# A change to a kernel

A Trainium2 kernel in raw Bass for eight cores. Each change is traced through the code before it is run; then its result is given, and at the end why.

## The inputs

From the reference program:

~~~python
kernel_name = 'mk_adj_preln_d1_adj_r2_325dd4'
~~~

The reference program's inputs, by name, type and shape, before any split over the cores:

~~~text
x: float32 [128, 120, 512]
adj: float32 [120, 120]
L0_gnn_W1: float32 [512, 128]
L0_gnn_b1: float32 [128]
L0_gnn_W2: float32 [128, 512]
L0_gnn_b2: float32 [512]
L0_gnn_g_w: float32 [128, 120]
L0_gnn_g_b: float32 [128]
L0_gnn_th_w: float32 [128, 120]
L0_gnn_th_b: float32 [128]
L0_gnn_ph_w: float32 [128, 120]
L0_gnn_ph_b: float32 [128]
L0_gnn_wo_w: float32 [120, 128]
L0_gnn_wo_b: float32 [120]
L0_gnn_bn_gamma: float32 [120]
L0_gnn_bn_beta: float32 [120]
L0_gnn_bn_mean: float32 [120]
L0_gnn_bn_var: float32 [120]
~~~

## The kernel

This version passes the check below. Parts that the changes do not touch are left out, as marked.

~~~python
from contextlib import ExitStack
import numpy as np
import concourse.bass as bass
from concourse import mybir
from concourse.alu_op_type import AluOpType as ALU
F32, F32R = mybir.dt.float32, mybir.dt.float32r
ACT = mybir.ActivationFunctionType
AX = mybir.AxisListType.X
P = 128
N, D, HID, CORES = 120, 512, 128, 8
BATCH = 128 // CORES
N1 = N + 1
DC = D // P
HALF = D // 2
STEPS = N - 2
# ... lines 16 to 24 stand in the diff
REFINE, LEAF_REFINE = (1, 3), 2
RUN = 15
RUNS = N // RUN
EPS = 2.0 ** -24
LN_EPS = 1e-5
BN_EPS = 1e-5
def shape_constants():
    p = np.arange(P)[:, None]
    n = np.arange(N)[None, :]
    parts = {
# ... lines 35 to 37 left out
        "last": np.broadcast_to(p == N - 1, (P, P)),
        "index": np.broadcast_to(n, (P, N)),
        "row": p,
        "frac": np.broadcast_to(np.arange(1, TRIED_MOST + 1)[None, :], (P, TRIED_MOST)),
# ... lines 42 to 52 left out
        self.engine, self.sem, self.n = engine, sem, 0
    def mark(self, ins):
        self.n += 1
        ins.then_inc(self.sem, 1)
    def wait(self, back=0):
        if self.n > back:
            self.engine.wait_ge(self.sem, self.n - back)
    def link(self, ins):
        self.mark(ins)
        self.wait()
# ... lines 63 to 66 left out
def gnn_block(nc, x, adj, W1, b1, W2, b2, g_w, g_b, th_w, th_b, ph_w, ph_b, wo_w, wo_b,
              bn_gamma, bn_beta, bn_mean, bn_var, consts, out):
    _, at = shape_constants()
    with ExitStack() as ctx:
        def sb(name, *shape):
            return ctx.enter_context(nc.sbuf_tensor(name, list(shape), F32))
        def sbr(name, *shape):
            return ctx.enter_context(nc.sbuf_tensor(name, list(shape), F32R))
        def sem(name):
            return ctx.enter_context(nc.semaphore(name))
        bank = [ctx.enter_context(nc.psum_tensor(f"bank{i}", [P, 512], F32)) for i in range(8)]
# ... lines 78 to 104 left out
        LQ = sb("LQ", P, 2 * N)
        F = sb("F", P, 3 * (STEPS + 2) + 1)
        RXS = sb("RXS", P, 2, N)
        RPS = sb("RPS", P, 2, N)
        yv = sb("yv", P, STEPS)
        sq = sb("sq", P, STEPS)
        SG = sb("SG", P, STEPS)
        SB = sb("SB", P, STEPS)
        v1 = sb("v1", P, STEPS)
        rv = sb("rv", P, STEPS)
        nw = sb("nw", P, STEPS)
# ... lines 116 to 122 stand in the diff
        q2 = sb("q2", P, STEPS)
        k2 = sb("k2", P, STEPS)
        qg = sb("qg", P, STEPS)
        TR = sb("TR", 1, 2 * N + 1)
        T = sb("T", P, 2 * N + 1)
        QT = sb("QT", P, N)
        V = sb("V", P, STEPS)
        VL = sb("VL", P, STEPS)
        dg = sb("dg", P, 4)
        PW = sb("PW", P, 2, STEPS)
# ... lines 133 to 138 left out
        lf = sb("lf", 1, 512)
        LR = sb("LR", 1, 2 * LEAF + 1)
        REC = sb("REC", 1, SWEEPS + 2, 32)
        RS = sb("RS", P, 32)
        RW = sb("RW", 1, 6, SWEEPS + 1)
        nF = sb("nF", 1, SWEEPS)
        PO = sb("PO", P, 2, SWEEPS)
        PB = sb("PB", P, 3, SWEEPS + 1)
        PK = sb("PK", P, 6, SWEEPS + 1)
# ... lines 148 to 163 left out
        PP = sb("PP", P, RUN + 1, 2 * RUNS)
        rP = sb("rP", P, RUN + 1, 2 * RUNS)
# ... lines 166 to 211 left out
        s_setv = sem("setup_on_dve")
        s_bn = sem("batch_norm_ready")
        s_w1 = sem("first_weights_scaled")
        s_x = sem("x_ready")
        s_dx = sem("x_dots")
        s_sq = sem("norm_ready")
        s_ax = sem("x_products")
        s_y = sem("y_ready")
        s_dy = sem("y_dots")
        s_rr = sem("pivot_dot")
# ... lines 222 to 228 stand in the diff
        s_pg = sem("p_ready")
        s_qg = sem("q_ready")
        s_row = sem("update_rows")
        s_xrow = sem("update_x_rows")
        s_rx = sem("x_rows_copied")
        s_Aq = sem("matrix_half_updated")
        s_A = sem("matrix_updated")
        s_end = sem("first_entry")
        s_T = sem("tridiagonal_row_ready_and_spread")
        s_V = sem("reflectors_ready")
        s_G = sem("reflector_dots")
        s_L = sem("reflector_factor_ready")
        s_pw = sem("power_product")
        s_pc = sem("power_copied")
        s_Q = sem("transform_ready")
        s_lw = sem("leaf_square_ready")
# ... lines 245 to 250 stand in the diff
        s_lb = sem("leaf_entry_ready")
        s_lt = sem("leaf_row_ready_and_spread")
        s_rd = sem("sweeps_done")
        s_rec = sem("sweeps_turned")
        s_lp = sem("sweeps_joined_on_dve")
        s_lq = sem("sweeps_joined_on_pe")
        s_tb = sem("leaf_results_turned_and_spread")
        s_lam = sem("largest_eigenvalue_spread")
        s_ind = sem("shifts_compared")
        s_cs = sem("shifts_counted")
# ... lines 261 to 298 left out
        s_pt = sem("probs_upper_ready")
        s_ptl = sem("probs_lower_ready")
        s_fa = sem("out_in_final_sum")
        s_fin = sem("final_product")
        s_res = sem("result_ready")
        s_xr = [sem("residual_loaded_0"), sem("residual_loaded_1")]
        s_st = [sem("stored_0"), sem("stored_1")]
        WEIGHTS = 16
        POOL0 = 4
# ... lines 308 to 314 stand in the diff
            sp.dma_start(C[:, :], consts).then_inc(s_adj, 16)
            for i, v in enumerate((bn_gamma, bn_beta, bn_mean, bn_var, wo_b)):
                sp.dma_start(bn[0:N, i:i + 1], column(v, N)).then_inc(s_w, 16)
            sp.dma_start(b1_col[:, :], column(b1, HID)).then_inc(s_w, 16)
            for t, w, b in ((gwb, g_w, g_b), (thb, th_w, th_b), (phb, ph_w, ph_b)):
                sp.dma_start(t[:, 0:N], w).then_inc(s_w, 16)
                sp.dma_start(t[:, N:N1], column(b, HID)).then_inc(s_w, 16)
            sp.dma_start(wo_sb[0:N, :], wo_w).then_inc(s_w, 16)
            sp.dma_start(w1_sb[:, :, :], W1.rearrange("(c p) h -> p c h", p=P)).then_inc(s_w, 16)
# ... lines 324 to 335 left out
            sp.dma_start(RS[0:SWEEPS, :], REC[0:1, 1:SWEEPS + 1, :]).then_inc(s_rec, 16)
# ... lines 337 to 353 left out
        def _(dve):
# ... lines 355 to 367 left out
            for zeros in (TR[:, :], XB[:, :, :], LR[:, :], REC[:, :, :], RW[:, :, :], PK[:, :, :], lf[:, :], SB[:, :], F[:, :]):
# ... lines 369 to 371 left out
            unit = F[:, 2:2 + 3 * (STEPS + 1)].rearrange("p (k g) -> p k g", g=3)[0:N, :, 0]
# ... lines 373 to 390 left out
            A1 = LQ[0:N, 0:N]
            ch.link(STT(out=A1, in0=A1, scalar=0.5, in1=ident[0:N, 0:N], op0=ALU.mult, op1=ALU.subtract))
            ch.wait()
            dve.tensor_copy(F[0:N - 1, 3:4], A1[0:N - 1, N - 1:N]).then_inc(s_x, 1)
            DX, AX_ = bank[3], bank[7]
            y1, xy, r11 = bank[4][:, 0:STEPS], bank[4][:, 128:128 + STEPS], bank[5][:, 0:STEPS]
            def x_(k, n):
                return F[0:n, 3 * k + 3:3 * k + 4]
# ... lines 399 to 403 left out
            def by_shift(v, n, tried):
                return v.unsqueeze(2).broadcast_to([P, n, tried])
            def by_row(v, n, tried):
                return v.unsqueeze(1).broadcast_to([P, n, tried])
            def bisect(call, n, a, e, an):
# ... lines 409 to 425 left out
                def counts(tried):
                    Q, r0, r1 = shifted(Qs, n, tried), rq[:, 0, 0:tried], rq[:, 1, 0:tried]
                    ch.link(TT(Q, by_shift(a, n, tried), by_row(sg[:, 0:tried], n, tried), ALU.subtract))
                    for i in range(1, h):
# ... lines 430 to 434 left out
                        ch.mark(dve.reciprocal(r0, Q[:, i - 1, :]))
                        if pair:
                            if i > 1:
                                ch.wait(back=1)
                            ch.mark(dve.reciprocal(r1, Q[:, j + 1, :]))
# ... lines 440 to 447 left out
                    ch.link(dve.reciprocal(r1, Q[:, h, :]))
                    ch.link(STT(out=Q[:, h - 1, :], in0=r1, scalar=nE2[:, h:h + 1],
                                in1=Q[:, h - 1, :], op0=ALU.mult, op1=ALU.add))
                    ch.link(TS(Q, Q, 0.0, None, ALU.is_lt))
# ... lines 452 to 480 left out
            def round_whole(n, a):
# ... lines 482 to 491 left out
                for i in range(1, n):
                    j = n - 1 - i
                    ch.wait(back=1)
                    ch.mark(dve.reciprocal(r0, Q[:, i - 1, :]))
                    ch.wait(back=1)
                    ch.mark(dve.reciprocal(r1, B[:, j + 1, :]))
# ... lines 498 to 504 left out
                ch.link(TS(K_, Q, 0.0, None, ALU.is_lt))
# ... lines 506 to 520 left out
                ch.mark(dve.reciprocal(ev[:, 4, 0:n - 1], dn[:, 0:n - 1]))
                ch.mark(dve.reciprocal(ev[:, 3, 1:n], up[:, 1:n]))
# ... lines 523 to 531 left out
            def factors(a):
                ch.mark(TS(DD[:, 0, :], a, lam, None, ALU.subtract))
                ch.mark(TS(DD[:, 1, :], a[:, ::-1], lam, None, ALU.subtract))
                def at_(t, i):
                    return t.rearrange("p g (b i) -> p (g b) i", i=RUN)[:, :, i].unsqueeze(2).broadcast_to([P, 2 * RUNS, 2])
# ... lines 537 to 546 left out
                    ch.mark(TT(ZZ[:, i + 2, :, :], zt[:, :, :], zs_[:, i % 2, :, :], ALU.add))
                ch.wait()
                ends = ZZ[:, RUN:RUN + 2, :, :].rearrange("p i (g b) v -> p i g b v", g=2)
                ch.link(dve.reciprocal(rr[:, :], ends[:, 0, :, 0, 0]))
                ch.link(STT(out=RR[:, :, 1], in0=rr[:, :], scalar=1e30, in1=ends[:, 1, :, 0, 0], op0=ALU.min, op1=ALU.mult))
                for b in range(1, RUNS - 1):
                    ch.link(TT(ry[:, 0, :, :], ends[:, :, :, b, 0], RR[:, :, b].unsqueeze(1).broadcast_to([P, 2, 2]), ALU.mult))
                    ch.link(TT(ry[:, 1, :, :], ry[:, 0, :, :], ends[:, :, :, b, 1], ALU.add))
                    ch.link(dve.reciprocal(rr[:, :], ry[:, 1, 0, :]))
                    ch.link(STT(out=RR[:, :, b + 1], in0=rr[:, :], scalar=1e30, in1=ry[:, 1, 1, :], op0=ALU.min, op1=ALU.mult))
                by_run = RR[:, :, :].rearrange("p g b -> p (g b)").unsqueeze(1).broadcast_to([P, RUN + 1, 2 * RUNS])
                ch.link(TT(PP[:, :, :], ZZ[:, 1:RUN + 2, :, 0], by_run, ALU.mult))
                ch.link(STT(out=PP[:, :, :], in0=PP[:, :, :], scalar=0.0, in1=ZZ[:, 1:RUN + 2, :, 1], op0=ALU.add, op1=ALU.add))
                ch.link(dve.reciprocal(rP[:, :, :], PP[:, :, :]))
                def side(t, g, lo_):
                    return t[:, lo_:lo_ + RUN, g * RUNS:(g + 1) * RUNS].rearrange("p i b -> p b i")
                def run_view(v):
                    return v.rearrange("p (b i) -> p b i", i=RUN)
                up, dn, ru, rd = (ev[:, i, 0:N] for i in range(1, 5))
                for g, q, r in ((0, dn, rd), (1, up[:, ::-1], ru[:, ::-1])):
                    ch.mark(STT(out=run_view(q), in0=side(rP, g, 0), scalar=1e25, in1=side(PP, g, 1), op0=ALU.min, op1=ALU.mult))
                    ch.mark(STT(out=run_view(r), in0=side(rP, g, 1), scalar=1e25, in1=side(PP, g, 0), op0=ALU.min, op1=ALU.mult))
            def twisted(n, e, an, refine, al, ends_too):
                _, up, dn, ru, rd, z = (ev[:, i, 0:n] for i in range(6))
                ch.wait()
                gam, oh2 = ev[:, 6, 0:n], ev[:, 7, 0:n]
                cum = ev[:, 6, 1:n + 1]
                gs, yt, yb, Pd, Pu = (XB[:, i, 0:n] for i in range(5))
                FD, FU = XB[:, 5, 1:n + 1], XB[:, 6, 0:n]
                if ends_too:
                    ch.mark(dve.reciprocal(rd[:, n - 1:n], dn[:, n - 1:n]))
                    ch.mark(dve.reciprocal(ru[:, 0:1], up[:, 0:1]))
                ch.link(TT(gam, dn, up, ALU.add))
                ch.link(TT(gs, gam, al, ALU.subtract))
                ch.link(absolute(gam, gs))
                ch.link(dve.tensor_reduce(t0, gam, AX, ALU.min))
                ch.link(TS(oh2, gam, t0, None, ALU.is_le))
# ... lines 584 to 624 left out
                    ch.wait(back=1)
                    ch.mark(TT(new, up, gs, ALU.subtract))
                    ch.wait()
                    ch.link(TT(new, new, dn, ALU.add))
                al = ev[:, 0, 0:n]
                ch.mark(TT(al, z, z, ALU.mult))
                ch.mark(dve.tensor_tensor_reduce(gs, z, zs[1], 1.0, 0.0, ALU.mult, ALU.add, bi[:, 11:12]))
                ch.wait(back=1)
                ch.link(dve.tensor_reduce(t0, al, AX, ALU.add))
                ch.mark(TT(t1, t1, bi[:, 11:12], ALU.mult))
# ... lines 635 to 644 stand in the diff
            def wide(v):
                return v.broadcast_to([1, LEAF])
            def o_(s):
                return REC[:, s + 1, 0:LEAF]
            def L_(s):
                return REC[:, s + 1, 16:16 + LEAF]
            done_at = {}
            def did(name, ins):
                lc.mark(ins)
                done_at[name] = lc.n
# ... lines 655 to 661 stand in the diff
                    did("S", dot2(L, S, Lk, X2, init=1e-37))
# ... lines 663 to 694 stand in the diff
                    after("e2")
                    did("rE", dve.reciprocal(rE, e2))
                elif name == "dlt":
                    after("t3", "rE")
                    STT(out=dlt, in0=t3, scalar=0.5, in1=rE, op0=ALU.mult, op1=ALU.mult).then_inc(s_lw, 1)
                elif name == "den":
                    dve.wait_ge(s_lr, s + 1)
                    did("den", STT(out=den, in0=root, scalar=sd, in1=dlt, op0=ALU.mult, op1=ALU.add))
                elif name == "rden":
                    after("den")
                    did("rden", dve.reciprocal(rden, den))
                elif name == "ns":
                    after("rden")
                    STT(out=ns, in0=rden, scalar=e2, in1=dp, op0=ALU.mult, op1=ALU.subtract).then_inc(s_ns, 1)
                elif name == "o":
                    dve.wait_ge(s_ns, s + 1)
                    did("o", TS(o, o_was, ns, 1e-8, ALU.add, ALU.add))
                elif name == "o2":
                    after("o")
                    did("o2", TT(o2, o, o, ALU.mult))
                elif name == "rc2":
                    after("o2")
# ... lines 717 to 737 stand in the diff
                for name in SCHEDULE[half_][i].split():
                    t = s - 1 if name in LATE and half_ == 0 else s
                    if 0 <= t < SWEEPS and k >= LEAF_AT:
                        leaf_step(name, t)
            def leaf_begin():
                ROW = LR[0:1, :]
                ch.mark(TT(ROW[:, 1:LEAF], SB[0:1, 0:LEAF - 1], SB[0:1, 0:LEAF - 1], ALU.mult))
                ch.mark(dve.tensor_copy(ROW[:, LEAF + 1:2 * LEAF + 1], SG[0:1, 0:LEAF]))
                ch.wait(back=1)
                ch.link(TT(ROW[:, 1:LEAF], ROW[:, 1:LEAF], xy[0:1, 0:LEAF - 1], ALU.mult))
# ... lines 748 to 761 left out
                ch.link(dve.reciprocal(t1, t0))
# ... lines 763 to 765 left out
                ch.link(dve.tensor_copy(lf[:, 0:48].rearrange("o (g i) -> o g i", g=3)[:, :, 0:LEAF],
                                        bank[2][0:1, 64:112].rearrange("o (g i) -> o g i", g=3)[:, :, 0:LEAF]))
                ch.link(dve.tensor_reduce(lmin, LAM, AX, ALU.min))
                ch.mark(dve.tensor_copy(base, lmin))
                ch.link(TS(LAM, LAM, lmin, None, ALU.subtract))
# ... lines 771 to 773 left out
                did("S", dve.tensor_reduce(S, L0, AX, ALU.add))
            lc = Chain(dve, s_leaf)
            for k in range(STEPS):
                m = N - 1 - k
                c, n = slice(k, k + 1), m - 1
                if k == LEAF_AT:
                    leaf_begin()
                leaf_part(k, 0)
                dve.wait_ge(s_sq, k + 1)
                ch.mark(TS(sgh[0:m], DX[0:m, 2:3], 0.0, 0.5, ALU.is_lt, ALU.subtract))
# ... lines 784 to 786 left out
                if k > 0:
                    ch.mark(STT(out=av[0:m], in0=x_(k - 1, m), scalar=DX[0:m, 1:2], in1=AX_[0:m, 0:1],
                                op0=ALU.mult, op1=ALU.subtract, reverse1=True))
# ... lines 790 to 792 left out
                ch.mark(STT(out=SG[0:m, c], in0=sq[0:m, c], scalar=1e-9, in1=sgh[0:m], op0=ALU.max, op1=ALU.mult))
                leaf_part(k, 1)
                if k > 0:
                    ch.wait(back=1)
                    STT(out=yv[0:m, c], in0=qg[0:m, k - 1:k], scalar=DX[0:m, 0:1], in1=av[0:m],
                        op0=ALU.mult, op1=ALU.subtract, reverse1=True).then_inc(s_y, 1)
# ... lines 799 to 801 left out
                ch.mark(TT(v1[0:m, c], DX[0:m, 2:3], SG[0:m, c], ALU.subtract))
                dve.reciprocal(SB[0:m, c], SG[0:m, c]).then_inc(s_sb, 1)
                leaf_part(k, 2)
                ch.wait()
                dve.reciprocal(rv[0:m, c], v1[0:m, c]).then_inc(s_rv, 1)
                leaf_part(k, 3)
                dve.wait_ge(s_sb, k + 1)
                dve.wait_ge(s_y, k + 1)
                ch.mark(TT(um[0:m], yv[0:m, c], SB[0:m, c], ALU.mult))
                dve.wait_ge(s_rv, k + 1)
                leaf_part(k, 4)
# ... lines 813 to 815 left out
                ch.mark(TT(dm[0:n], cols[0:n, c] if k > 0 else A1[0:n, n:n + 1], um[0:n], ALU.subtract))
                leaf_part(k, 5)
                dve.wait_ge(s_dy, k + 1)
                ch.mark(STT(out=nw[0:m, c], in0=SB[0:m, c], scalar=xy[0:m, c], in1=y1[0:m, c],
                            op0=ALU.mult, op1=ALU.subtract))
                ch.wait(back=1)
                TT(F[0:n, 3 * k + 4:3 * k + 5], dm[0:n], rv[0:n, c], ALU.mult).then_inc(s_pg, 1)
                leaf_part(k, 6)
                ch.wait()
                dve.wait_ge(s_xms, k + 1)
                STT(out=x_(k + 1, n), in0=xms[0:n, c], scalar=nw[0:n, c], in1=um[0:n],
# ... lines 827 to 843 stand in the diff
                leaf_part(k, 11)
            lc.wait()
            dve.memset(RW[:, 2:6, :], 0.0).then_inc(s_rd, 1)
            a, e = T[:, 0:N], T[:, N:2 * N]
            ch.mark(dve.tensor_copy(TR[0:1, N + 1:N + 1 + STEPS], SG[0:1, :]))
            ch.mark(TT(TR[0:1, 1:1 + STEPS], SB[0:1, :], SB[0:1, :], ALU.mult))
            ch.mark(dve.tensor_copy(TR[0:1, 2 * N - 1:2 * N], x_(STEPS, 1)))
            dve.wait_ge(s_A, STEPS)
            ch.mark(dve.tensor_copy(TR[0:1, N - 1:N], A1[0:1, 0:1]))
# ... lines 853 to 857 left out
            X = F[:, 3:3 + 3 * STEPS].rearrange("p (k g) -> p k g", g=3)[0:N, :, 0]
            ch.mark(TT(V[0:N, :], X, SB[0:N, :], ALU.mult))
# ... lines 860 to 867 left out
            ch.link(dve.reciprocal(dg[0:STEPS, 1:2], dg[0:STEPS, 0:1]))
# ... lines 869 to 887 left out
            negative = rP.rearrange("p i b -> p (i b)")[:, 0:N]
            ch.wait()
            ch.mark(TS(negative, ev[:, 2, 0:N], 0.0, None, ALU.is_lt))
# ... lines 891 to 906 left out
            rows_ = RW[:, :, 0:SWEEPS]
            fr, act_, aa = rows_[:, 0], rows_[:, 3], rows_[:, 2]
            lc.mark(dve.tensor_tensor_scan(RW[:, 4, 0:SWEEPS], fr, fr, 0.0, ALU.add, ALU.bypass))
# ... lines 910 to 915 left out
            lc.mark(TS(act_, rows_[:, 4], LEAF - 2.5, None, ALU.is_lt))
# ... lines 917 to 920 left out
            inA, E, zA, zB, c_, aE7, dA, dB, ndef, sg7, rz, thr = (sgn[:, 16 + 7 * i:23 + 7 * i] for i in range(12))
# ... lines 922 to 929 left out
            lc.mark(dve.tensor_copy(PO[0:LEAF, :, :], bank[5][0:LEAF, 0:128].rearrange("p (g s) -> p g s", g=2)[:, :, 0:SWEEPS]))
            ch.wait()
            ch.mark(absolute(aE7, E))
            lc.mark(dve.tensor_copy(PB[0:LEAF, :, 0:SWEEPS],
                                    bank[6][0:LEAF, 0:3 * (SWEEPS + 1)].rearrange("p (g s) -> p g s", g=3)[:, :, 0:SWEEPS]))
            ch.mark(TS(c_, E, 0.0, 2.0, ALU.is_ge, ALU.mult))
            oT, LT_ = PO[0:LEAF, 0, :], PO[0:LEAF, 1, :]
            thrB, aaB, actB = (PB[0:LEAF, i, 0:SWEEPS] for i in range(3))
            keep, fac, neg, oW = (PK[0:LEAF, i, 0:SWEEPS] for i in range(4))
            latest, Wx = PK[0:LEAF, 4, :], PK[0:LEAF, 5, :]
            lc.wait()
            lc.mark(TT(keep, LT_, thrB, ALU.is_lt))
            ch.wait()
            ch.mark(TS(c_, c_, -1.0, None, ALU.add))
            lc.mark(TT(fac, oT, oT, ALU.mult))
            ch.wait()
            ch.mark(TT(c_, c_, zc[:, 1:8, 0], ALU.mult))
            lc.mark(dve.tensor_tensor_scan(latest[:, 0:SWEEPS][:, ::-1], aaB[:, ::-1], aaB[:, ::-1], 0.0, ALU.max, ALU.max))
            lc.wait()
            lc.mark(STT(out=keep, in0=actB, scalar=0.5, in1=keep, op0=ALU.is_lt, op1=ALU.max))
            ch.wait()
            ch.mark(TT(c_, c_, zc[:, 0:7, LEAF - 1], ALU.add))
# ... lines 952 to 954 left out
            lc.mark(STT(out=neg, in0=latest[:, 1:SWEEPS + 1], scalar=-1.0, in1=aaB, op0=ALU.add, op1=ALU.mult))
# ... lines 956 to 966 left out
            SEG = SWEEPS // 4
# ... lines 968 to 974 left out
            ch.mark(dve.reciprocal(dA, dA))
            dve.wait_ge(s_lq, 2)
            lc.mark(dve.reciprocal(PC[0:LEAF, 4:5], bank[5][0:LEAF, 128:129]))
# ... lines 978 to 980 left out
            ch.mark(dve.reciprocal(dB, dB))
# ... lines 982 to 991 left out
            lc.mark(dve.reciprocal(PC[0:LEAF, 4:5], bank[5][0:LEAF, 128:129]))
# ... lines 993 to 1008 left out
            lc.mark(dve.reciprocal(PC[0:LEAF, 4:5], bank[5][0:LEAF, 128:129]))
# ... lines 1010 to 1014 left out
            ch.mark(absolute(zB, c_))
# ... lines 1016 to 1024 left out
            lc.mark(dve.reciprocal(PC[0:LEAF, 4:5], bank[5][0:LEAF, 128:129]))
            dve.wait_ge(s_setup, 2)
            ch.wait()
            ch.mark(dve.reciprocal(rz[:, 0:1], bi[:, 7:8]))
# ... lines 1029 to 1033 left out
            lc.mark(dve.tensor_copy(PC[0:LEAF, 0:1], Wx[:, SWEEPS:SWEEPS + 1]))
            ch.wait()
            ch.mark(TS(zA, zA, rz[:, 0:1], 2.0 ** 0.5, ALU.mult, ALU.mult))
            lc.mark(TT(oW, oT, Wx[:, 0:SWEEPS], ALU.mult))
# ... lines 1038 to 1041 left out
            ch.mark(TS(thr[:, 0:1], bank[7][:, 0:1], 8.0 * EPS, None, ALU.mult))
            dve.wait_ge(s_lq, 6)
            W, MSK, cs, keep_, c, cL, q, o, oh = (lf[:, 16 + 16 * i:16 + 16 * i + LEAF] for i in range(9))
            (S, SW, Lmax, rSW, dp, e2u, e2, A1, d_l, d_m, dd, Gs, sgnS, fac1, nz, bneg, nneg, Ls) = (
                lf[:, 420 + i:421 + i] for i in range(18))
            fac, base = fac1, lf[:, 440:441]
            lc.mark(dve.tensor_copy(lf[:, 16:64].rearrange("o (g i) -> o g i", g=3)[:, :, 0:LEAF],
                                    bank[3][0:1, 64:112].rearrange("o (g i) -> o g i", g=3)[:, :, 0:LEAF]))
            ch.wait()
            ch.mark(TS(ndef, zA, thr[:, 0:1], None, ALU.is_gt))
            WG = RW[:, 4, 0:SWEEPS]
            lc.mark(dve.tensor_copy(WG, bank[3][0:1, 0:SWEEPS]))
            ch.mark(TS(sg7, c_, 0.0, -2.0, ALU.is_ge, ALU.mult))
            lc.wait()
            lc.mark(dve.tensor_tensor_reduce(RW[:, 5, 0:SWEEPS], WG, PK[0:1, 2, 0:SWEEPS], -1.0, 0.0, ALU.mult, ALU.add, Gs))
# ... lines 1057 to 1069 left out
            lc.mark(dve.tensor_tensor_scan(RW[:, 5, 0:SWEEPS], WG, WG, 1.0, ALU.mult, ALU.bypass))
            ch.mark(TS(nD, ndef, -1.0, 1.0, ALU.mult, ALU.add))
            sgnS = RW[:, 5, SWEEPS - 1:SWEEPS]
# ... lines 1073 to 1079 left out
            lc.mark(dve.tensor_reduce(Lmax, Wk, AX, ALU.max))
# ... lines 1081 to 1083 left out
            lc.mark(dve.reciprocal(rSW, SW))
            ch.wait()
            ch.mark(TT(reach[:, 1:2], d1[:, 0:1], inA[:, 3:4], ALU.mult))
            lc.mark(STT(out=oh, in0=Wk, scalar=Lmax, in1=LAM, op0=ALU.is_ge, op1=ALU.mult))
# ... lines 1088 to 1092 left out
            lc.mark(dve.tensor_reduce(base, oh, AX, ALU.max))
            lc.wait()
            lc.mark(TS(o, LAM, base, None, ALU.subtract))
# ... lines 1096 to 1098 left out
            lc.mark(dot(A1, o, Wk))
            ch.mark(TT(reach[:, 2:3], d1[:, 0:1], nA[:, 1:2], ALU.mult))
            lc.wait()
            lc.mark(TS(dp, A1, rSW, None, ALU.mult))
# ... lines 1103 to 1105 left out
            lc.mark(TS(c, o, dp, None, ALU.subtract))
            ch.wait()
            ch.mark(TT(reach[:, 4:5], d1[:, 0:1], inA[:, 5:6], ALU.mult))
            lc.mark(TS(d_l, dp, base, None, ALU.add))
            lc.wait()
            lc.mark(TT(cL, c, Wk, ALU.mult))
            ch.mark(TT(reach[:, 6:7], d1[:, 0:1], nA[:, 5:6], ALU.mult))
            lc.mark(TT(d_m, Ls, d_l, ALU.subtract))
# ... lines 1114 to 1116 left out
            lc.mark(dot2(q, e2u, cL, c))
# ... lines 1118 to 1120 left out
            lc.mark(TS(e2, e2u, rSW, None, ALU.mult))
            ch.wait()
            ch.mark(dve.tensor_reduce(t0, sg7, AX, ALU.add))
            lc.mark(TT(bneg, d_l, d_m, ALU.is_ge))
            lc.mark(TS(d_m, d_m, lmin, None, ALU.add))
            ch.wait()
            ch.mark(TS(c_[:, 0:1], z[:, 0:1], 0.0, 2.0, ALU.is_ge, ALU.mult))
            lc.mark(TS(d_l, d_l, lmin, None, ALU.add))
            ch.mark(TT(c_[:, 1:2], reach[:, 0:1], nD[:, 0:1], ALU.mult))
            lc.wait()
            lc.mark(STT(out=dd, in0=d_m, scalar=EPS * EPS, in1=d_l, op0=ALU.mult, op1=ALU.mult))
            ch.wait()
            ch.mark(TS(c_[:, 0:1], c_[:, 0:1], -1.0, None, ALU.add))
            lc.wait()
            lc.mark(absolute(dd, dd))
            ch.mark(TT(c_[:, 1:2], c_[:, 1:2], inA[:, 0:1], ALU.mult))
            lc.wait()
            lc.mark(TT(nz, e2, dd, ALU.is_gt))
            lc.mark(TS(cs, cs, 0.0, None, ALU.is_lt))
# ... lines 1140 to 1148 left out
            lc.mark(TS(fac, nneg, 0.0, 2.0, ALU.is_ge, ALU.mult))
# ... lines 1150 to 1156 left out
            dve.tensor_tensor(lf[:, 500:501], sgnS, fac, ALU.mult).then_inc(s_setv, 1)
# ... lines 1158 to 1161 left out
            ch.link(TT(c_[0:N, 0:1], c_[0:N, 0:1], sgn[0:N, 120:121], ALU.mult))
            ch.link(TT(c_[0:N, 0:1], c_[0:N, 0:1], c_[0:N, 1:2], ALU.mult))
            ch.link(TT(t0[0:N], t0[0:N], c_[0:N, 0:1], ALU.add))
# ... lines 1165 to 1215 left out
            def sums(b, par):
                dve.wait_ge(s_exp, DC * (b + 1))
                dve.reciprocal(rsum[:, par, :], ssum[:, par, :]).then_inc(s_rs, 1)
# ... lines 1219 to 1253 left out
        def _(act):
            RX = bank[6], bank[1]
            def p_term(k):
                n = N - 2 - k
                if k >= 2:
                    act.wait_ge(s_A, k - 1)
                act.wait_ge(s_row, k + 1)
                act.activation(RPS[0:n, k % 2, 0:n], bank[0][0:n, 0:n], ACT.Copy,
                               scale=F[0:n, 3 * k + 3:3 * k + 4]).then_inc(s_rx, 1)
            def x_term(k):
                n = N - 2 - k
                act.wait_ge(s_qg, k + 1)
                act.wait_ge(s_xrow, k + 1)
                act.activation(RXS[0:n, k % 2, 0:n], RX[k % 2][0:n, 0:n], ACT.Copy,
# ... lines 1268 to 1274 stand in the diff
            def leaf_root(s):
                act.wait_ge(s_lw, s + 1)
                act.activation(root, dlt, ACT.Sqrt, scale=dlt, bias=e2).then_inc(s_lr, 1)
# ... lines 1278 to 1284 stand in the diff
                act.wait_ge(s_dx, k + 1)
# ... lines 1286 to 1299 stand in the diff
            x_term(STEPS - 1)
            act.wait_ge(s_V, 1)
            act.wait_ge(s_pw, 1)
            act.activation(VT[0:STEPS, :], bank[6][0:STEPS, 0:N][:, ::-1], ACT.Copy)
            act.activation(WT[0:STEPS, :], bank[6][0:STEPS, 0:N], ACT.Copy).then_inc(s_pc, 1)
            act.wait_ge(s_pw, 2)
            act.activation(PT[0:STEPS, 0, :], bank[2][0:STEPS, 128:128 + STEPS], ACT.Copy).then_inc(s_pc, 1)
            for j in range(FACTORS):
                act.wait_ge(s_pw, j + 3)
                if j < FACTORS - 1:
                    act.activation(WT[0:STEPS, :], bank[6][0:STEPS, 0:N], ACT.Copy)
                    act.activation(PW[0:STEPS, 1 - j % 2, :], bank[2][0:STEPS, 0:STEPS], ACT.Copy)
                    act.activation(PT[0:STEPS, 1 - j % 2, :], bank[2][0:STEPS, 128:128 + STEPS],
                                   ACT.Copy).then_inc(s_pc, 1)
                else:
                    act.activation(WT[0:STEPS, :], bank[6][0:STEPS, 0:N][:, ::-1], ACT.Copy,
                                   scale=dg[0:STEPS, 2:3]).then_inc(s_pc, 1)
            act.wait_ge(s_pw, FACTORS + 3)
            act.activation(QT[0:N, :], bank[5][0:N, 0:N], ACT.Copy).then_inc(s_Q, 1)
            def row_sum(b, par):
# ... lines 1320 to 1322 left out
                act.activation(scr[0:N, :], xin[0:N, par, :], ACT.Copy,
# ... lines 1324 to 1335 left out
            def keep_relu_t(b, par):
# ... lines 1337 to 1339 left out
                act.activation(rlT[:, par, :, :], bank[7][:, 0:DC * N].rearrange("p (c n) -> p c n", c=DC),
                               ACT.Copy).then_inc(s_yev, 1)
            def keep_first(b, par):
                act.wait_ge(s_ymm, b + 1)
                act.wait_ge(s_yrstd, b + 1)
                act.activation(Y[0:N, b * HID:(b + 1) * HID], bank[1][0:N, 0:HID], ACT.Copy,
                               scale=st[0:N, par, 5:6]).then_inc(s_act, 1)
# ... lines 1347 to 1358 left out
            act.activation(fw[0:N1, 0:2, :], bank[3][0:N1, 0:2 * HID].rearrange("p (g h) -> p g h", g=2), ACT.Copy)
            act.activation(fwH[0:N1, 0:2, :], bank[3][0:N1, 0:2 * HID].rearrange("p (g h) -> p g h", g=2), ACT.Copy)
            act.activation(b2_all[:, :], bank[4][:, :], ACT.Copy)
            act.activation(w2H[:, :], w2_sb[:, :], ACT.Copy)
            act.wait_ge(s_bn, 4)
            act.activation(woS[0:N, :], wo_sb[0:N, :], ACT.Copy, scale=bnw[0:N, 1:2])
            act.activation(id1[0:N, 0:N], ident[0:N, 0:N], ACT.Copy)
            act.activation(id1[0:N, N:N1], bnw[0:N, 3:4], ACT.Identity, scale=bnw[0:N, 1:2],
# ... lines 1367 to 1370 left out
            act.activation(Yt[0:N, :], bank[1][0:N, 0:N], ACT.Copy).then_inc(s_ur, 1)
            act.wait_ge(s_ur, 3)
            act.activation(UR[0:N, :], bank[2][0:N, 0:N], ACT.Copy).then_inc(s_ur, 1)
# ... lines 1374 to 1379 left out
            def stage1b(b, par):
# ... lines 1381 to 1383 left out
                act.activation(psiH[0:N1, par, :], bank[2][0:N1, 0:HALF], ACT.Copy).then_inc(s_ps, 1)
# ... lines 1385 to 1387 left out
                act.activation(gTH[:, par, :, :], bank[3][:, 0:2 * N].rearrange("p (m n) -> p m n", m=2),
                               ACT.Copy).then_inc(s_gt, 1)
# ... lines 1390 to 1399 left out
            def stage2(b, par):
                if b >= 1:
                    act.wait_ge(s_fin, b)
                for m in range(2):
                    act.wait_ge(s_ptmm, 2 * b + m + 1)
                    act.activation(prH[:, m, :], bank[6 + m][:, :], ACT.Copy).then_inc(s_pt, 1)
# ... lines 1406 to 1419 left out
        def _(pool):
            pool.memset(bi[:, 8:9], -0.5).then_inc(s_pool, 1)
            pool.memset(bi[:, 9:10], -1.0 / D).then_inc(s_pool, 1)
            pool.memset(bi[:, 10:11], D * LN_EPS).then_inc(s_pool, 1)
            pool.memset(bi[:, 13:14], BN_EPS).then_inc(s_pool, 1)
            pool.wait_ge(s_pool, POOL0)
            pool.wait_ge(s_setv, 1)
            pool.tensor_tensor(col[0:N, 7:8], col[0:N, 3:4], bi[0:N, 8:9], ALU.pow).then_inc(s_setup, 1)
            A1 = LQ[0:N, 0:N]
# ... lines 1429 to 1438 stand in the diff
                pool.wait_ge(s_rx, 2 * k + 1)
                if k + 1 < STEPS:
                    pool.tensor_tensor(colp[0:n, k + 1:k + 2], A1[0:n, n - 1:n], RPS[0:n, par, n - 1:n],
                                       ALU.subtract).then_inc(s_colp, 1)
                    pool.wait_ge(s_ax, k + 2)
                pool.tensor_tensor(A1[r, r], A1[r, r], RPS[r, par, r], ALU.subtract).then_inc(s_Aq, 1)
                if k + 1 < STEPS:
                    pool.wait_ge(s_colp, k + 1)
                pool.wait_ge(s_rx, 2 * k + 2)
                if k + 1 < STEPS:
                    pool.tensor_tensor(cols[0:n, k + 1:k + 2], colp[0:n, k + 1:k + 2], RXS[0:n, par, n - 1:n],
                                       ALU.subtract).then_inc(s_col, 1)
# ... lines 1451 to 1476 stand in the diff
                               ALU.mult).then_inc(s_w1, 1)
            def ln(b, par):
                pool.wait_ge(s_ysum, b + 1)
                if b >= 2:
                    pool.wait_ge(s_ysq, b - 1)
                pool.tensor_tensor(st[0:N, par, 1:2], st[0:N, par, 0:1], bi[0:N, 9:10],
                                   ALU.mult).then_inc(s_ymean, 1)
                pool.wait_ge(s_ysq, b + 1)
                pool.tensor_tensor(st[0:N, par, 3:4], st[0:N, par, 2:3], bi[0:N, 10:11],
# ... lines 1486 to 1506 left out
            def normalise(b, par):
# ... lines 1508 to 1510 left out
                for c in range(0, DC, DC // 2):
                    half_ = slice(c, c + DC // 2)
                    pool.tensor_tensor(prn[:, half_, :], pr[:, half_, :],
                                       rsum[:, par, half_].unsqueeze(2).broadcast_to([P, DC // 2, HALF]),
# ... lines 1515 to 1540 left out
        def _(pe):
# ... lines 1542 to 1549 left out
            A1 = LQ[0:N, 0:N]
            def spread(v, n):
                return v.broadcast_to([v.shape[0], n])
# ... lines 1553 to 1565 left out
            def rows(k):
# ... lines 1567 to 1570 left out
                mm(bank[0][0:n, 0:n], spread(F[0:n, 3 * k + 4:3 * k + 5], n), ident[0:n, 0:n], start=True,
                   stop=True).then_inc(s_row, 1)
            def x_rows(k):
# ... lines 1574 to 1576 left out
                mm(RX[k % 2][0:n, 0:n], spread(F[0:n, 3 * k + 3:3 * k + 4], n), ident[0:n, 0:n], start=True,
                   stop=True).then_inc(s_xrow, 1)
            for k in range(STEPS):
                m = N - 1 - k
                x_k = F[0:m, 3 * k + 3:3 * k + 4]
                if k == LEAF_AT:
# ... lines 1583 to 1586 left out
                mm(bank[3][0:m, 0:4], spread(x_k, m), F[0:m, 3 * k:3 * k + 4], start=True, stop=True).then_inc(s_dx, 1)
                if k >= 2:
                    pe.wait_ge(s_A, k - 1)
# ... lines 1590 to 1592 left out
                mm(bank[4][0:m, k:k + 129:128], spread(yv[0:m, k:k + 1], m), F[0:m, 3 * k + 2:3 * k + 4], start=True,
# ... lines 1594 to 1661 left out
            for i in range(2):
                pe.transpose(bank[5][0:LEAF, 64 * i:64 * i + SWEEPS], RS[0:SWEEPS, 16 * i:16 * i + LEAF],
                             ident[0:SWEEPS, 0:SWEEPS])
# ... lines 1665 to 1669 left out
            mm(bank[6][0:LEAF, 0:3 * (SWEEPS + 1)], ones[0:1, 0:LEAF],
               RW[0:1, 1:4, :].rearrange("o g s -> o (g s)"), start=True, stop=True).then_inc(s_lq, 1)
            pe.wait_ge(s_ur, 2)
            mm(bank[2][0:N, 0:N], Yt[0:N, :], QT[0:N, :], start=True, stop=True).then_inc(s_ur, 1)
            for g in range(4):
                pe.wait_ge(s_lp, g + 2)
                mm(bank[5][0:LEAF, 128:129], ones[0:LEAF, 0:LEAF],
                   PK[0:LEAF, 5, (g + 1) * SWEEPS // 4:(g + 1) * SWEEPS // 4 + 1], start=True, stop=True).then_inc(s_lq, 1)
            pe.wait_ge(s_lp, 6)
            mm(bank[3][0:1, 0:SWEEPS], ones[0:LEAF, 0:1], PK[0:LEAF, 3, 0:SWEEPS], start=True, stop=True)
# ... lines 1680 to 1684 left out
            mm(bank[3][0:N, 0:1], ones[0:1, 0:N], lf[0:1, 500:501], start=True, stop=True).then_inc(s_tb, 1)
# ... lines 1686 to 1811 left out
~~~

## The check

Each version is built for the chip and then run in the instruction-level simulator with its race detector on. The run must end, and the outputs must be finite and agree with the reference within bounds. A version can fail by a data race, a semaphore race, a deadlock, NaN or inf, wrong values, a read of memory that it has not written, or a refusal by the build. The simulator fills memory that was never written with NaN and refuses most reads of bytes that still belong to an earlier tile.

## Change 1, to the kernel above

~~~diff
--- before.py
+++ after.py
@@ -16,9 +16,9 @@
 FACTORS = 7
 LEAF = 15
 LEAF_AT = LEAF + 1
-SCHEDULE = (("Lk X2", "S", "rS", "A1", "Ln dp", "", "", "c", "cL c2", "Lmax e2", "t3 rE", "dlt"),
-            ("", "", "", "", "den", "", "", "rden", "ns", "o", "nf f o2", "thr X1 rc2"))
-LATE = ("Lk", "X2")
+SCHEDULE = (("", "rc2", "Lk", "X2", "S", "rS A1", "", "dp", "c", "", "cL", "e2 t3"),
+            ("", "rE", "dlt", "", "Lmax", "", "", "den", "rden", "ns nf", "o", "o2 thr"))
+LATE = ("rc2", "Lk", "X2")
 SWEEPS = 48
 TRIED_FIRST, TRIED, TRIED_LAST = 10, 16, 8
 TRIED_MOST = max(TRIED_FIRST, TRIED, TRIED_LAST)
@@ -116,7 +116,6 @@
         xms = sb("xms", P, STEPS)
         colp = sb("colp", P, STEPS)
         cols = sb("cols", P, STEPS)
-        xsb = sb("xsb", P, STEPS)
         gam = sb("gam", P, STEPS)
         gr = sb("gr", P, STEPS)
         q1 = sb("q1", P, STEPS)
@@ -222,7 +221,8 @@
         s_rv = sem("reciprocals_ready")
         s_sb = sem("norm_reciprocal_ready")
         s_gr = sem("factors_ready")
-        s_xsb = sem("x_over_norm_ready")
+        s_q2 = sem("x_coefficient_sum_ready")
+        s_k2 = sem("x_coefficient_ready")
         s_xms = sem("x_factor_ready")
         s_colp = sem("column_half_updated")
         s_col = sem("column_updated")
@@ -245,6 +245,10 @@
         s_lr = sem("leaf_root_ready")
         s_leaf = sem("leaf_step")
         s_lm = sem("leaf_entry_before_last_ready")
+        s_ln = sem("leaf_normalised")
+        s_lc2 = sem("leaf_squares_ready")
+        s_lf = sem("leaf_far_ready")
+        s_lx = sem("leaf_near_part_ready")
         s_ld = sem("leaf_entries_multiplied")
         s_dp = sem("leaf_mean_ready")
         s_ns = sem("leaf_shift_ready")
@@ -308,7 +312,7 @@
         block = ctx.enter_context(nc.Block())
         def column(v, n):
             return v.rearrange("(n o) -> n o", o=1)
-        t3_done = {}
+        rS_done, c_done, t3_done, nf_done = {}, {}, {}, {}
         @block.sync
         def _(sp):
             sp.dma_start(A0[0:N, :], adj).then_inc(s_adj, 16)
@@ -635,10 +639,11 @@
                 ch.mark(dve.reciprocal(bi[:, 12:13], t0))
                 ch.wait()
                 ch.link(STT(out=lam, in0=bi[:, 12:13], scalar=t1, in1=lam, op0=ALU.mult, op1=ALU.add))
-            (S, Lmax, base, A1_, rS, dp, e2, t3, rE, d_l, dlt, sd, d_m, dd, root, den, rden, ns, lmin, e2s) = (
-                lf[:, 400 + i:401 + i] for i in range(20))
-            Ln, c_, cL, c2, o2, rc2, X1, X2, Lk, q1_, q2_, q3_ = (
-                lf[:, 48 + 16 * i:48 + 16 * i + LEAF] for i in range(12))
+            (S, Lmax, base, A1_, rS, dp, e2, t3, rE, d_l, dlt, sd, d_m, dd, root, den, rden, ns, lmin) = (
+                lf[:, 400 + i:401 + i] for i in range(19))
+            Ln, c_, c2, X1, X2, q1_, q2_, q3_ = (
+                lf[:, 48 + 16 * i:48 + 16 * i + LEAF] for i in range(8))
+            cL, o2, rc2, Lk = (bank[2][0:1, 128 + 16 * i:128 + 16 * i + LEAF] for i in range(4))
             LAM, W, L0 = (lf[:, 16 * i:16 * i + LEAF] for i in range(3))
             def dot2(to, acc, a, b, init=0.0):
                 return dve.tensor_tensor_reduce(to, a, b, 1.0, init, ALU.mult, ALU.add, acc)
@@ -655,7 +660,7 @@
             def after(*names):
                 dve.wait_ge(s_leaf, max(done_at[name] for name in names))
             def leaf_step(name, s):
-                nf, f, thr = nF[:, s:s + 1], RW[:, 0, s:s + 1], RW[:, 1, s:s + 1]
+                nf, thr = nF[:, s:s + 1], RW[:, 1, s:s + 1]
                 o, o_was, L = o_(s), o_(s - 1), L_(s)
                 if name == "S" and s > 0:
                     after("X2")
@@ -663,32 +668,30 @@
                 elif name == "rS":
                     after("S")
                     did("rS", dve.reciprocal(rS, S))
+                    rS_done[s] = lc.n
                 elif name == "A1":
                     after("S")
                     did("A1", dot2(q3_, A1_, o_was, L))
                 elif name == "Lmax":
                     after("S")
                     did("Lmax", dve.tensor_reduce(Lmax, L, AX, ALU.max))
-                elif name == "Ln":
-                    after("rS")
-                    did("Ln", TT(Ln, L, wide(rS), ALU.mult))
                 elif name == "dp":
                     after("A1", "rS")
                     TT(dp, A1_, rS, ALU.mult).then_inc(s_dp, 1)
                 elif name == "c":
                     dve.wait_ge(s_dp, s + 1)
                     did("c", TT(c_, o_was, wide(dp), ALU.subtract))
+                    c_done[s] = lc.n
                 elif name == "cL":
-                    after("c", "Ln")
+                    after("c")
+                    dve.wait_ge(s_ln, s + 1)
                     did("cL", TT(cL, c_, Ln, ALU.mult))
-                elif name == "c2":
-                    after("c")
-                    did("c2", TT(c2, c_, c_, ALU.mult))
                 elif name == "e2":
                     after("cL")
                     did("e2", dot2(q1_, e2, cL, c_, init=1e-30))
                 elif name == "t3":
-                    after("cL", "c2")
+                    after("cL")
+                    dve.wait_ge(s_lc2, s + 1)
                     did("t3", dot2(q2_, t3, cL, c2))
                     t3_done[s] = lc.n
                 elif name == "rE":
@@ -717,21 +720,17 @@
                     did("rc2", dve.reciprocal(rc2, o2))
                 elif name == "nf":
                     dve.wait_ge(s_ld, s + 1)
-                    did("nf", TT(nf, dd, e2s, ALU.is_lt))
-                elif name == "f":
-                    dve.wait_ge(s_ld, s + 1)
-                    did("f", TT(f, dd, e2s, ALU.is_ge))
+                    did("nf", STT(out=nf, in0=dd, scalar=EPS ** 2, in1=e2, op0=ALU.mult, op1=ALU.is_lt))
+                    nf_done[s] = lc.n
                 elif name == "thr":
                     after("nf", "Lmax")
                     did("thr", TS(thr, nf, 1e30, Lmax, ALU.mult, ALU.add))
-                elif name == "X1":
-                    after("f")
-                    did("X1", TT(X1, c2, wide(f), ALU.mult))
                 elif name == "Lk":
                     after("thr")
                     did("Lk", STT(out=Lk, in0=L, scalar=thr, in1=Ln, op0=ALU.is_lt, op1=ALU.mult))
                 elif name == "X2":
-                    after("rc2", "X1", "nf")
+                    after("rc2", "nf")
+                    dve.wait_ge(s_lx, s + 1)
                     did("X2", STT(out=X2, in0=rc2, scalar=nf, in1=X1, op0=ALU.mult, op1=ALU.add))
             def leaf_part(k, i):
                 s, half_ = divmod(k - LEAF_AT, 2)
@@ -827,17 +826,24 @@
                     op0=ALU.mult, op1=ALU.add).then_inc(s_x, 1)
                 leaf_part(k, 7)
                 dve.wait_ge(s_rr, k + 1)
-                ch.mark(STT(out=q1[0:m, c], in0=SG[0:m, c], scalar=r11[0:m, c], in1=y1[0:m, c],
-                            op0=ALU.mult, op1=ALU.subtract))
-                leaf_part(k, 8)
-                ch.wait()
-                ch.mark(TT(q2[0:m, c], q1[0:m, c], nw[0:m, c], ALU.add))
-                leaf_part(k, 9)
-                ch.wait()
-                dve.wait_ge(s_gr, 2 * k + 2)
-                ch.mark(STT(out=k2[0:m, c], in0=q2[0:m, c], scalar=-1.0, in1=gr[0:m, c], op0=ALU.mult, op1=ALU.mult))
-                leaf_part(k, 10)
-                ch.wait()
+                if k >= LEAF_AT:
+                    ch.mark(STT(out=q1[0:m, c], in0=SG[0:m, c], scalar=r11[0:m, c], in1=y1[0:m, c],
+                                op0=ALU.mult, op1=ALU.subtract, reverse1=True))
+                    leaf_part(k, 8)
+                    ch.wait()
+                    TT(q2[0:m, c], q1[0:m, c], nw[0:m, c], ALU.subtract).then_inc(s_q2, 1)
+                    leaf_part(k, 9)
+                    leaf_part(k, 10)
+                    dve.wait_ge(s_k2, k - LEAF_AT + 1)
+                else:
+                    ch.mark(STT(out=q1[0:m, c], in0=SG[0:m, c], scalar=r11[0:m, c], in1=y1[0:m, c],
+                                op0=ALU.mult, op1=ALU.subtract))
+                    ch.wait()
+                    ch.mark(TT(q2[0:m, c], q1[0:m, c], nw[0:m, c], ALU.add))
+                    ch.wait()
+                    dve.wait_ge(s_gr, 2 * k + 2)
+                    ch.mark(STT(out=k2[0:m, c], in0=q2[0:m, c], scalar=-1.0, in1=gr[0:m, c], op0=ALU.mult, op1=ALU.mult))
+                    ch.wait()
                 dve.wait_ge(s_pg, k + 1)
                 STT(out=qg[0:n, c], in0=x_(k, n), scalar=k2[0:n, c], in1=F[0:n, 3 * k + 4:3 * k + 5],
                     op0=ALU.mult, op1=ALU.add).then_inc(s_qg, 1)
@@ -1268,7 +1274,10 @@
                                scale=qg[0:n, k:k + 1]).then_inc(s_rx, 1)
             def scalar(i):
                 return lf[:, 400 + i:401 + i]
-            dp, e2, t3, d_l, dlt, sd, d_m, dd, root, e2s = (scalar(i) for i in (5, 6, 7, 9, 10, 11, 12, 13, 14, 19))
+            rS, e2, t3, d_l, dlt, sd, d_m, dd, root = (scalar(i) for i in (4, 6, 7, 9, 10, 11, 12, 13, 14))
+            def leaf_normal(s):
+                act.wait_ge(s_leaf, rS_done[s])
+                act.activation(lf[:, 48:48 + LEAF], REC[:, s + 1, 16:16 + LEAF], ACT.Copy, scale=rS).then_inc(s_ln, 1)
             def leaf_sign(s):
                 act.wait_ge(s_leaf, t3_done[s])
                 act.activation(sd, t3, ACT.Sign, bias=tiny[0:1])
@@ -1278,7 +1287,6 @@
             def leaf_entries(s):
                 act.wait_ge(s_lb, 2 * s + 1)
                 act.activation(d_m, dlt, ACT.Identity, scale=2.0, bias=d_l).then_inc(s_lm, 1)
-                act.activation(e2s, e2, ACT.Copy, scale=EPS ** -2)
                 act.wait_ge(s_lm, s + 1)
                 act.activation(dd, d_m, ACT.Abs, scale=d_l).then_inc(s_ld, 1)
             for k in range(STEPS):
@@ -1286,14 +1294,14 @@
                 act.activation(sq[0:N - 1 - k, k:k + 1], bank[3][0:N - 1 - k, 3:4], ACT.Sqrt,
                                scale=4.0).then_inc(s_sq, 1)
                 s, half_ = divmod(k - LEAF_AT, 2)
-                turned = 0 <= s < SWEEPS and half_ == 1
                 if k >= 1:
                     p_term(k - 1)
-                if turned:
-                    leaf_sign(s)
                 if k >= 1:
                     x_term(k - 1)
-                if turned:
+                if 0 <= s < SWEEPS and half_ == 0:
+                    leaf_normal(s)
+                if 0 <= s < SWEEPS and half_ == 1:
+                    leaf_sign(s)
                     leaf_root(s)
                     leaf_entries(s)
             p_term(STEPS - 1)
@@ -1429,10 +1437,10 @@
             def x_factor(k):
                 m, c = N - 1 - k, slice(k, k + 1)
                 pool.wait_ge(s_sb, k + 1)
-                pool.tensor_tensor(xsb[0:m, c], SB[0:m, c], F[0:m, 3 * k + 3:3 * k + 4], ALU.mult).then_inc(s_xsb, 1)
-                pool.wait_ge(s_xsb, k + 1)
                 pool.wait_ge(s_rv, k + 1)
-                pool.tensor_tensor(xms[0:m, c], xsb[0:m, c], rv[0:m, c], ALU.mult).then_inc(s_xms, 1)
+                pool.tensor_tensor(gam[0:m, c], SB[0:m, c], rv[0:m, c], ALU.mult).then_inc(s_gr, 1)
+                pool.wait_ge(s_gr, 2 * k + 1)
+                pool.tensor_tensor(xms[0:m, c], gam[0:m, c], F[0:m, 3 * k + 3:3 * k + 4], ALU.mult).then_inc(s_xms, 1)
             def update(k):
                 n, par = N - 2 - k, k % 2
                 r = slice(0, n - 1 if k + 1 < STEPS else n)
@@ -1451,26 +1459,38 @@
                     x_factor(k + 1)
                 pool.wait_ge(s_Aq, k + 1)
                 pool.tensor_tensor(A1[r, r], A1[r, r], RXS[r, par, r], ALU.subtract).then_inc(s_A, 1)
+            base, dp, d_l, ns = (lf[:, 400 + i:401 + i] for i in (2, 5, 9, 17))
+            c_, c2, X1 = (lf[:, 48 + 16 * i:48 + 16 * i + LEAF] for i in (1, 2, 3))
+            def near_part(s):
+                far = RW[:, 0, s:s + 1]
+                pool.wait_ge(s_leaf, nf_done[s])
+                pool.tensor_scalar(far, nF[:, s:s + 1], -1.0, 1.0, ALU.mult, ALU.add).then_inc(s_lf, 1)
+                pool.wait_ge(s_lf, s + 1)
+                pool.tensor_tensor(X1, c2, far.broadcast_to([1, LEAF]), ALU.mult).then_inc(s_lx, 1)
             x_factor(0)
             for k in range(STEPS):
                 c = slice(k, k + 1)
                 m = N - 1 - k
+                if 0 <= k - 2 - LEAF_AT < 2 * SWEEPS and (k - LEAF_AT) % 2 == 0:
+                    near_part((k - 2 - LEAF_AT) // 2)
                 if k >= 1:
                     update(k - 1)
-                pool.wait_ge(s_sb, k + 1)
-                pool.wait_ge(s_rv, k + 1)
-                pool.tensor_tensor(gam[0:m, c], SB[0:m, c], rv[0:m, c], ALU.mult).then_inc(s_gr, 1)
-                pool.wait_ge(s_gr, 2 * k + 1)
                 pool.tensor_tensor(gr[0:m, c], gam[0:m, c], rv[0:m, c], ALU.mult).then_inc(s_gr, 1)
+                if k >= LEAF_AT:
+                    pool.wait_ge(s_q2, k - LEAF_AT + 1)
+                    pool.wait_ge(s_gr, 2 * k + 2)
+                    pool.tensor_tensor(k2[0:m, c], q2[0:m, c], gr[0:m, c], ALU.mult).then_inc(s_k2, 1)
                 s, half_ = divmod(k - LEAF_AT, 2)
                 if 0 <= s < SWEEPS and half_ == 0:
                     pool.wait_ge(s_dp, s + 1)
                     pool.wait_ge(s_lb, 2 * s)
-                    pool.tensor_tensor(lf[:, 409:410], lf[:, 405:406], lf[:, 402:403], ALU.add).then_inc(s_lb, 1)
+                    pool.tensor_tensor(d_l, dp, base, ALU.add).then_inc(s_lb, 1)
+                    pool.wait_ge(s_leaf, c_done[s])
+                    pool.tensor_tensor(c2, c_, c_, ALU.mult).then_inc(s_lc2, 1)
                 if 0 <= s < SWEEPS and half_ == 1:
                     pool.wait_ge(s_ns, s + 1)
                     pool.wait_ge(s_lb, 2 * s + 1)
-                    pool.tensor_tensor(lf[:, 402:403], lf[:, 402:403], lf[:, 417:418], ALU.subtract).then_inc(s_lb, 1)
+                    pool.tensor_tensor(base, base, ns, ALU.subtract).then_inc(s_lb, 1)
             update(STEPS - 1)
             pool.wait_ge(s_w, 16 * WEIGHTS)
             pool.tensor_scalar(w1_sb[:, :, :], w1_sb[:, :, :], float(D) ** 0.5, 1.0, ALU.mult,
~~~

### Trace

1. The hunks in order.
   - `SCHEDULE` and `LATE` are rewritten; "Ln", "c2", "f" and "X1" leave the VectorE list and `rc2` becomes late.
   - `xsb` and `s_xsb` go. Semaphores `s_q2`, `s_k2`, `s_ln`, `s_lc2`, `s_lf`, `s_lx` arrive, with dicts `rS_done`, `c_done`, `nf_done`.
   - `lf` vectors are renumbered; `cL, o2, rc2, Lk` move to `bank[2]` row 0, columns 128 to 190.
   - `leaf_step` changes `nf`, `cL`, `t3`, `X2`.
   - From k = 16, `q1`/`q2` change sign and `k2` moves to GpSimd.
   - ScalarE gains `leaf_normal`, loses `e2s`, and runs `leaf_sign` after `x_term`.
   - GpSimd's `x_factor` computes `gam`; it gains `near_part`, `c2` and `k2`.

2. Addresses. The new vectors start at 48+16i: `Ln` 48, `c_` 64, `c2` 80, `X1` 96. ScalarE writes `lf[:, 48:63]`; GpSimd takes i = 1, 2, 3. Both match. Scalars: GpSimd takes `base` 2, `dp` 5, `d_l` 9, `ns` 17, and ScalarE takes `rS` 4 and e2 6; all match the tuple of 19. `lmin` stays at 418, and `e2s` has no printed reader left.

3. Schedule, s = 0. At k = 16: rS and A1 at part 5, dp 7, c 8, cL 10, e2 and t3 11. At k = 17: rE 1, dlt 2, Lmax 4, den 7, rden then ns and nf 8 and 9, o 10, o2 and thr 11. At k = 18: rc2, Lk, X2 of sweep 0 at parts 1 to 3, then S of sweep 1 at 4. Every `after` name is already in `done_at`, and for late steps it holds the right sweep. At k = 112, s is 48: `t` = 47 lets the late steps run and keeps S(48) out. The dicts are filled by the VectorE block, which is traced before ScalarE's and GpSimd's.

4. PSUM operands: is any instruction given two PSUM tensors? e2 reads `cL` and `c_`; t3 `cL` and `c2`; X2 `rc2` and `X1`; S `Lk` and `X2`; rc2 only `o2`. Each has one PSUM input, as the Trainium skill's PSUM page requires of VectorE, and the writes are fp32. GpSimd touches `c2`, `c_`, `X1`, `far`, all SBUF, so its ban on PSUM is kept.

5. Bank 2 against other engines. The step matmuls printed use banks 0, 1, 3, 4, 6; the printed views name 3, 4, 5, 7. Bank 2 gives the leaf row (columns 64 to 111), read in `leaf_begin` before any of these writes. Later products into it follow `s_V`, which VectorE can only reach after `lc.wait()`. Some TensorE lines are left out; no printed one overlaps.

6. `Ln`. `leaf_normal(s)` waits `s_leaf >= rS_done[s]`, reads L_(s), increments `s_ln`; `cL` waits `s_ln >= s+1`. Could sweep 1 overwrite `Ln` while Lk(0) reads it? S(1) waits for X2(0), marked after Lk(0), and rS(1) follows S(1). Ordered. rS(1) cannot overwrite a scale in use, since cL(0) waited for `s_ln`.

7. `c2` and `X1`. c2(s) waits `c_done[s]`, and t3(s) waits `s_lc2`. c(s+1) comes after t3(s), so `c_` is safe. Does `near_part` see a finished `c2`, given that GpSimd order is no barrier? It waits `nf_done[s]`; that count includes t3(s), which waited for `s_lc2`. `far` to `X1` is closed by `s_lf`. X1(s+1) waits `nf_done[s+1]`, past X2(s). c2(s+1) follows `s_dp` s+2, past X2(s), which waited for `s_lx`, so the X1 read is over.

8. Counts. `near_part` runs at k = 18, 20, ..., 112, sweeps 0 to 47; X2(s) waits for s+1 in the same step. Last: X2(47) needs 48 and gets it. The later VectorE read of `RW` row 0 is ordered through `s_lf`, `s_lx`. The memset covers rows 2 to 5 only.

9. `ns` now stands directly before `nf`: can ns(s+1) overwrite the value GpSimd still subtracts from `base`? ns(s+1) follows den(s+1), thus `s_lr`, thus t3(s+1), which waits for c2(s+1). GpSimd issues that only after `wait_ge(s_lb, 2(s+1))`, the increment of the subtraction. Closed. dp(s+1) follows nf(s), whose `s_ld` follows `s_lb` 2s+1. Closed too.

10. `s_gr`. x_factor(0) gives 1, gr(0) 2, x_factor(1) in update(0) 3, gr(1) 4. The waits 2k+1 and 2k+2 agree. gr(k) lost its waits on `s_sb` and `s_rv`, but x_factor(k) on the same queue has both and waits for `gam`. VectorE's wait 2k+2 for k < 16 names gr(k).

11. `k2`. Old: q1 = SG*r11 - y1, q2 = q1 + nw, k2 = -q2*gr. New: q1 = y1 - SG*r11, q2 = q1 - nw, the negative; k2 = q2*gr. Equal. `s_q2` and `s_k2` both reach k-15. `ch.wait()` before q2 still completes the read of banks 4 and 5 before the next step. `nf` becomes dd*2^-48 < e2, the same test, and far = 1 - nf replaces f.

12. Deadlock, k = 18. ScalarE finishes both terms of step 17 before `leaf_normal(1)` waits at VectorE part 5. GpSimd runs near_part(0), update(17), gr, then waits for q2, produced after part 8; VectorE's parts 9 and 10 need only `s_ln`. t3 at part 11 waits for c2, whose needs (dp, c, base) were met at parts 7, 8 and step 17. At k = 17 den needs root, after terms of step 16; nf needs `s_lb` 1, given at step 16. X2(0) at part 3 needs near_part(0), ahead of anything of step 18. x_factor(18) in update(17) needs `s_sb`, `s_rv`, parts 2 and 3. No cycle.

13. `leaf_sign` now sits directly before `leaf_root`. `s_lr` on root covers `sd`, because ScalarE's queue is strict FIFO by the Trainium skill's PSUM page, and t3 is guarded by `t3_done`. Operand `gam*x` uses a product that existed before, so no new range appears.

14. No fault was found. The riskiest access is GpSimd's read of `c2` in `near_part` together with the rewrite of `c2` one sweep later; `pool.wait_ge(s_leaf, nf_done[s])` and X2's wait on `s_lx` close it. Left-out TensorE lines leave slight doubt over bank 2. The forecast is a pass.

Verdict before the run: it passes the check (chance of passing: 85 in 100).

### Result

The version failed with a data race.

~~~text
RaceCondition: Single-core race (core 0)
READ(LQ) without proper synchronization with prior op WRITE(LQ) which is Pool instruction #19, but this READ is only synchronized with Pool instructions through #18.
Prior Instruction I-11356 :  PL TensorTensor wait:S[matrix_half_updated]>=1 out=[dt.float32@LQ_set:[[240, 117], [1, 117]]] in=[dt.float32@LQ_set:[[240, 117], [1, 117]], dt.float32@RXS_set:[[240, 117], [1, 117]]] op=AluOpType.subtract  update:S[matrix_updated]++1
Current Instruction I-11359 :  PL TensorTensor wait:S[x_rows_copied]>=3 out=[dt.float32@colp_set+2:[[118, 117], [1, 1]]] in=[dt.float32@LQ_set+116:[[240, 117], [1, 1]], dt.float32@RPS_set+236:[[240, 117], [1, 1]]] op=AluOpType.subtract  update:S[column_half_updated]++1
~~~

## Trying a fix

The message names update(1): the `colp` subtraction at `s_rx` >= 3 reads column 116 of `A1`, which the final subtraction of update(0), Pool #19, wrote with its `s_A` increment. Before the change, `gam` was issued after update(k-1), and the Pool wait for `s_gr` 2k+1 therefore also covered that subtraction. Change 1 moved `gam` into `x_factor`, which runs before the final subtraction, so the wait was lost. `s_rx` 2k+1 does not supply it: `p_term(k)` waits only for `s_A` k-1, and not at all at k = 1. From k = 16 the `s_gr` 2k+2 wait before `k2` happens to cover it. The read needs `s_A` >= k. A wait inside `update` names exactly that dependency for every k, whereas restoring the old `gam` place would undo the change.

~~~diff
--- before.py
+++ after.py
@@ -1445,4 +1445,6 @@
                 n, par = N - 2 - k, k % 2
                 r = slice(0, n - 1 if k + 1 < STEPS else n)
+                if k >= 1:
+                    pool.wait_ge(s_A, k)
                 pool.wait_ge(s_rx, 2 * k + 1)
                 if k + 1 < STEPS:
~~~

update(k-1) leaves `s_A` at exactly k, so the wait orders the `colp` read after every earlier `A1` subtraction. The increment comes from an earlier instruction of the same queue whose needs are met before it, so no cycle arises, and later `s_A` increments follow the wait. No storage is added. What remains is a fault that the early stop hid, most likely in the leaf handover or in bank 2 against left-out lines; the printed orderings there look closed. Chance of passing: 84 in 100.

The patched version passed the check.

The run confirms that no `colp` read is left unordered and that nothing hidden behind the race fails the check; the patched version was not run on a chip. The wait supplies the ordering that the message reports missing, gives up no part of the change, and is redundant from k = 16. It could also stand directly before `colp`, the only read that the printed lines leave without it. Putting `gam` back would undo one part, not "the change".

## Why change 1 failed

A Pool read of bytes that an earlier Pool instruction wrote needs a wait covering that write or an explicit drain: this is the checker's rule, and the removed wait on a later Pool instruction had met it by accident. Both operands start at partition 0, so each Q7 core reads only partitions it wrote. The Trainium skill's GPSIMD page places the stale read between different cores, so likely only the checker objects, and a chip would then give the same values without the added wait (not run).

The trace in hindsight. Step 10 went wrong. It noted that gr(k) "lost its waits on `s_sb` and `s_rv`" and asked only whether `gam` was finished. It did not treat the removed `pool.wait_ge(s_gr, 2 * k + 1)` as a wait that stood after the `s_A` write, and never looked at the next Pool reader of `A1`.

Writing out Pool's queue from `update(0)` to `update(1)` would have shown the gap. The neighbouring in-place subtraction appears covered, because `s_ax` k + 2 should lie behind TensorE's `s_A` wait, which would make `colp` the single exposed reader. The line that raises `s_ax` is left out, so this part is inferred.

Step 12 walked k = 17 and 18, where the new `2 * k + 2` wait hides the gap. Step 14's forecast of a pass was false, and it rests on that omission. Its doubt about bank 2 did not come true: the patched version passed.

To carry over. When a change moves a Pool instruction and drops its wait, list every earlier Pool write that the wait also covered, and check the later Pool readers of each in every iteration. Here the exposed ones were the early iterations, which the new `if` leaves without a replacement wait.
